# A change to a kernel

A Trainium2 kernel in raw Bass. Each change is traced through the code before it is run; then its result is given, and at the end why.

## The inputs

From the reference program:

~~~python
kernel_name = 'mk_adj_preln_d2_adj_r2_764b65'
~~~

The reference program's inputs, by name, type and shape:

~~~text
x: float32 [16, 512, 256]
adj: float32 [16, 512, 512]
L0_gnn_W1: float32 [512, 256]
L0_gnn_b1: float32 [512]
L0_gnn_gamma: float32 [512]
L0_gnn_beta: float32 [512]
L0_gnn_W2: float32 [256, 512]
L0_gnn_b2: float32 [256]
L1_gnn_Wv: float32 [256, 256]
L1_gnn_bv: float32 [256]
L1_gnn_aw: float32 [512, 1]
L1_gnn_ab: float32 [1]
L1_gnn_Wk: float32 [3, 256, 256]
L1_gnn_bk: float32 [3, 256]
~~~

## The kernel

This version passes the check below. Parts that the changes do not touch are left out, as marked.

~~~python
from contextlib import ExitStack
import math
import concourse.bass as bass
from concourse import mybir
P = 128
F32 = mybir.dt.float32
F32R = mybir.dt.float32r
I32 = mybir.dt.int32
ALU = mybir.AluOpType
ACT = mybir.ActivationFunctionType
FIRST_WAIT = 13
EPS_LN = 1e-5
EPS_ROW = 1e-12
SLOPE = 0.2
MID = (1.0 + SLOPE) / 2
ARM = (1.0 - SLOPE) / 2
class Step:
    def __init__(self, k4, par, k=None, batches=None):
        self.k4 = k4
        self.par = par
        self.k = k
        have = (lambda d: True) if k is None else (lambda d: 0 <= k + d < batches)
        self.here, self.prev, self.prev2, self.next, self.next2 = (have(d) for d in (0, -1, -2, 1, 2))
def at(s, ahead, tile=3):
    return s.k4 + (4 * ahead + tile + 1)
# ... lines 26 to 29 left out
def wait(eng, sem, value):
    if not isinstance(value, int) or value > 0:
        eng.wait_ge(sem, value)
def run_steps(eng, batches, body, setup=None):
    last = batches - 2
# ... lines 35 to 45 left out
def build(nc, x, adj, adj_t, w1_t, b1, gamma, beta, w2_t, b2, wv_t, bv, aw, ab, wk, bk, out):
    NB, C, D = x.shape
    HID = w1_t.shape[1]
    TI = C // P
    TD = D // P
    TH = HID // P
    assert (TI, TD, TH) == (4, 2, 4) and NB % 2 == 0
    D2 = D + 2
    WX = D2 + 2 * D
    with ExitStack() as ctx:
        def sb(name, shape, dt):
            return ctx.enter_context(nc.sbuf_tensor(name, [P] + shape, dt))
        def sem(name):
            return ctx.enter_context(nc.semaphore(name))
        ps0 = ctx.enter_context(nc.psum_tensor("ps0", [P, 4, 512], F32))
        ps1 = ctx.enter_context(nc.psum_tensor("ps1", [P, 4, 512], F32))
# ... lines 62 to 67 left out
        h_f = sb("h_f", [TI, D], F32)
        h_hi = sb("h_hi", [TI, D2], F32R)
        h_lo = sb("h_lo", [TI, D], F32R)
# ... lines 71 to 76 left out
        g_f = xl
# ... lines 78 to 86 left out
        e_sb = sb("e_sb", [TI, C], F32)
# ... lines 88 to 90 left out
        st_x = sb("st_x", [8, 6], F32)
        mv_x = sb("mv_x", [8, 2], F32)
        v_x = sb("v_x", [8], F32)
        minus_half = sb("minus_half", [8], F32)
        rs_x = sb("rs_x", [8], F32)
        nb_x = sb("nb_x", [8], F32)
# ... lines 97 to 101 left out
        landed_0 = sb("landed_0", [1], F32)
        landed_1 = sb("landed_1", [1], F32)
        be_cnt = sb("be_cnt", [TI], F32)
        be = sb("be", [2, TI], F32)
# ... lines 106 to 114 left out
        w1_hi = sb("w1_hi", [TD, HID], F32R)
        w1_lo = sb("w1_lo", [TD, HID], F32R)
        w2_hi = sb("w2_hi", [TH, D], F32R)
        w2_lo = sb("w2_lo", [TH, D], F32R)
        wk_hi = sb("wk_hi", [TD, WX], F32R)
        wk_lo = sb("wk_lo", [TD, WX], F32R)
# ... lines 121 to 124 left out
        c0_row = sb("c0_row", [D], F32)
        gam_c = sb("gam_c", [TH], F32)
        bet_c = sb("bet_c", [TH], F32)
        aw_c = sb("aw_c", [TD, 2], F32)
        bv_c = sb("bv_c", [TD], F32)
        ab_c = sb("ab_c", [1], F32)
# ... lines 131 to 137 stand in the diff
        bk_f = x1[:, 0, 0:3, :]
        beta_f = g_f[:, :, 0:P]
        bv_f = g_f[:, 0:TD, P:2 * P]
        ones_f = x1[:, 1, 2, 0:P]
        inv_f = hw[:, 0:P]
        gam_f = adjt_sb[:, 1, 0, :].rearrange("p (a b) -> p a b", b=P)
# ... lines 144 to 150 left out
        su_ones, su_pool, su_rows, su_pe, su_c = (sem(n) for n in ("su_ones", "su_pool", "su_rows", "su_pe", "su_c"))
        su_w2, su_wk = sem("su_w2"), sem("su_wk")
        su_w1hi, su_w2hi, su_wkhi = (sem(n) for n in ("su_w1hi", "su_w2hi", "su_wkhi"))
        su_w1lo, su_w2lo, su_wklo = (sem(n) for n in ("su_w1lo", "su_w2lo", "su_wklo"))
        pe_m, pe_u, pe_z, pe_nt, pe_y, pe_g, pe_o = (
            sem(n) for n in ("pe_m", "pe_u", "pe_z", "pe_nt", "pe_y", "pe_g", "pe_o"))
        pe_xt, pe_y2, pe_si, pe_y10, pe_p, pe_v = (
            sem(n) for n in ("pe_xt", "pe_y2", "pe_si", "pe_y10", "pe_p", "pe_v"))
        ac_hf, ac_m, ac_u, ac_relu, ac_nt, ac_y, ac_g = (
            sem(n) for n in ("ac_hf", "ac_m", "ac_u", "ac_relu", "ac_nt", "ac_y", "ac_g"))
        ac_xl, ac_v, ac_xt, ac_y2, ac_abs, ac_er, ac_exp, ac_a, ac_y10, ac_p = (
            sem(n) for n in ("ac_xl", "ac_v", "ac_xt", "ac_y2", "ac_abs", "ac_er", "ac_exp", "ac_a", "ac_y10", "ac_p"))
        po_xb, h_hi_made, h_lo_made, po_skip, po_out, po_y0, po_plo, po_glo = (
            sem(n) for n in ("po_xb", "h_hi_made", "h_lo_made", "po_skip", "po_out", "po_y0",
                             "po_plo", "po_glo"))
        dv_inc, dv_inct, dv_hw, dv_a, dv_alo = (sem(n) for n in ("dv_inc", "dv_inct", "dv_hw", "dv_a", "dv_alo"))
        dv_bec, dv_be, dv_mlo, dv_ulo, dv_dn, dv_z, dv_ntlo, dv_ylo, dv_g, dv_x1 = (
            sem(n) for n in ("dv_bec", "dv_be", "dv_mlo", "dv_ulo", "dv_dn", "dv_z", "dv_ntlo",
                             "dv_ylo", "dv_g", "dv_x1"))
        dv_stx, dv_st1, dv_mvx, po_rsx, dv_nbx, dv_str, dv_mvr, po_rsr, po_vx, po_vr, su_half = (
            sem(n) for n in ("dv_stx", "dv_st1", "dv_mvx", "po_rsx", "dv_nbx", "dv_str", "dv_mvr", "po_rsr",
# ... lines 172 to 178 left out
        def f32(ap):
            return ap.bitcast(F32)
# ... lines 181 to 195 left out
        def _(sp):
# ... lines 197 to 269 left out
        def _(pool):
# ... lines 271 to 289 left out
            def rs_of_x(s):
                lo_t, hi_t = (0 if s.next else TI), (2 * TI if s.prev else TI)
                wait(pool, dv_mvx, at(s, 1))
                pool.tensor_scalar(v_x[:, lo_t:hi_t], mv_x[:, lo_t:hi_t, 1], EPS_LN, 1.0, ALU.add,
                                   ALU.mult).then_inc(po_vx, 4)
                wait(pool, po_vx, at(s, 1))
                pool.tensor_tensor(rs_x[:, lo_t:hi_t], v_x[:, lo_t:hi_t], minus_half[:, lo_t:hi_t],
                                   ALU.pow).then_inc(po_rsx, 4)
            def h_hi_of(s, t):
                pool.tensor_scalar(h_hi[:, t, 0:D], h_f[:, t, :], 1.0, 0.0, ALU.mult,
                                   ALU.add).then_inc(h_hi_made, 1)
            def h_lo_of(s, t):
                wait(pool, h_hi_made, at(s, 1, t))
                pool.tensor_tensor(h_lo[:, t, :], h_f[:, t, :], f32(h_hi[:, t, 0:D]),
                                   ALU.subtract).then_inc(h_lo_made, 1)
            def skip_of(s, t):
                o = 1 - s.par
                wait(pool, ac_hf, at(s, 1, t))
                wait(pool, po_xb, at(s, 1, t))
                pool.tensor_tensor(skip[:, o, t, :], skip[:, o, t, :], h_f[:, t, :],
                                   ALU.add).then_inc(po_skip, 1)
            def y0_of(s):
                for t in range(TI):
                    wait(pool, ac_y10, at(s, -1, t))
                    pool.tensor_tensor(y10[:, t, D:], y10[:, t, D:], bk_row[:, :], ALU.add).then_inc(po_y0, 1)
            def h_parts(s):
                if s.next:
                    wait(pool, pe_m, at(s, 0))
                    for t in range(TI):
                        skip_of(s, t)
                        h_hi_of(s, t)
                        h_lo_of(s, t)
            def step(s):
                q, o = s.par, 1 - s.par
                if s.k == -1:
                    pool.wait_ge(su_half, 1)
                    rs_of_pair(s, 0)
                    rs_of_pair(s, 2)
# ... lines 328 to 333 stand in the diff
                    wait(pool, ld_x, dma_at(s, 0))
                    wait(pool, dv_x1, at(s, -1))
                    for c in range(TI):
                        pool.tensor_tensor(skip[:, o, c, :], xin[:, c, :], b2_row[:, :], ALU.add).then_inc(po_xb, 1)
                if s.k not in (-1, 0):
                    h_parts(s)
                if s.prev2 and s.prev:
                    for t in range(TI - 1):
                        wait(pool, ac_v, at(s, -2, t))
                        pool.tensor_tensor(x1[:, q, t, :], y10[:, t, D:], x1[:, q, t, :], ALU.add).then_inc(po_out, 1)
                if s.here:
                    wait(pool, dv_mvr, at(s, 0))
                    pool.tensor_scalar(v_r[:, :], mv_r[:, :, 1], EPS_LN, 1.0, ALU.add, ALU.mult).then_inc(po_vr, 4)
                    wait(pool, po_vr, at(s, 0))
                    pool.tensor_tensor(rs_r[:, :], v_r[:, :], minus_half[:, 0:TI], ALU.pow).then_inc(po_rsr, 4)
                if s.prev2 and s.prev:
                    for t in range(TI - 1, TI):
                        wait(pool, ac_v, at(s, -2, t))
                        pool.tensor_tensor(x1[:, q, t, :], y10[:, t, D:], x1[:, q, t, :], ALU.add).then_inc(po_out, 1)
                if s.k == 0:
                    rs_of_x(s)
                    wait(pool, pe_m, at(s, 0))
# ... lines 356 to 362 stand in the diff
                if s.here and s.next:
                    for t in range(TI):
                        wait(pool, ac_g, at(s, 0, t))
                        pool.tensor_tensor(g_lo[:, t, :], g_f[:, t, :], f32(g_hi[:, t, :]),
                                           ALU.subtract).then_inc(po_glo, 1)
                if s.k == 0:
                    pool.wait_ge(dv_inct, 2 * TI)
# ... lines 370 to 372 left out
                    wait(pool, dv_x1, at(s, 0))
                    for d in range(TD):
                        pool.tensor_tensor(wk_lo[:, d, :], wk_f[:, d, :], f32(wk_hi[:, d, :]),
                                           ALU.subtract).then_inc(su_wklo, 1)
                if s.prev:
                    for t in range(TI):
                        wait(pool, ac_p, at(s, -1, t))
                        pool.tensor_tensor(p_lo[:, t, :], y10[:, t, 0:D], f32(p_hi[:, t, :]),
                                           ALU.subtract).then_inc(po_plo, 1)
                if s.prev and not s.here:
                    y0_of(s)
                if s.here and not s.next:
                    for h in range(2):
                        pair = slice(TI + 2 * h, TI + 2 * h + 2)
                        pool.wait_ge(dv_vx, h + 1)
# ... lines 388 to 394 stand in the diff
                    pool.tensor_tensor(skip[:, 0, c, :], xin[:, c, :], b2_row[:, :], ALU.add).then_inc(po_xb, 1)
                for c in range(TI):
                    pool.wait_ge(po_xb, c + 1)
                    pool.wait_ge(ac_hf, c + 1)
                    pool.tensor_tensor(skip[:, 0, c, :], skip[:, 0, c, :], h_f[:, c, :],
                                       ALU.add).then_inc(po_skip, 1)
                pool.wait_ge(ld_w, 16 * n_w)
                for c in range(TD):
                    last = pool.tensor_scalar(bv_f[:, c, :], ones_f, bv_c[:, c:c + 1], 0.0, ALU.mult, ALU.add)
                last.then_inc(su_rows, 1)
                pool.tensor_tensor(bk_row[:, :], bk_f[:, 0, :], bk_f[:, 1, :], ALU.add).then_inc(su_rows, 1)
                pool.wait_ge(su_rows, 2)
                pool.tensor_tensor(bk_row[:, :], bk_row[:, :], bk_f[:, 2, :], ALU.add).then_inc(su_rows, 1)
                pool.wait_ge(su_rows, 3)
            run_steps(pool, NB, step, setup)
        @block.scalar
        def _(act):
# ... lines 412 to 415 left out
            act.dma_start(ab_c[:, :], rows(ab, 1)).then_inc(ld_w, 16)
# ... lines 417 to 420 left out
            for c in range(TH):
                last = act.activation(gam_f[:, c, :], inv_f, ACT.Copy, scale=gam_c[:, c:c + 1])
            last.then_inc(su_gb, 1)
            for c in range(TH):
                last = act.activation(beta_f[:, c, :], ones_f, ACT.Copy, scale=bet_c[:, c:c + 1])
            last.then_inc(su_gb, 1)
            def step(s):
                q, o = s.par, 1 - s.par
                if s.here:
                    for d in range(TD):
                        wait(act, pe_u, at(s, 0, 2 * d + 1))
                        act.activation(part_a[:, d, :], ps0[:, d, :], ACT.Copy).then_inc(ac_u, 2)
                def x_of(t):
                    if s.prev:
# ... lines 435 to 441 stand in the diff
                                       scale=rs_x[:, TI + t:TI + t + 1]).then_inc(ac_xl, 1)
                def relu(t):
                    if s.here:
                        wait(act, dv_z, at(s, 0, t))
                        act.activation(r_sb[:, t, :], r_sb[:, t, :], ACT.Relu).then_inc(ac_relu, 1)
                def xt_of(t):
                    if s.prev:
                        wait(act, pe_xt, at(s, -1, 2 * t + 1))
                        act.activation(xt_hi[:, t * 512:(t + 1) * 512], ps0[:, t, :], ACT.Copy).then_inc(ac_xt, 2)
                def h_of(t):
                    if s.next:
                        if s.k == -1 and t % 2 == 0:
                            wait(act, dv_nbx, at(s, 1, t + 1))
                        elif t == 0:
                            wait(act, dv_nbx, at(s, 1))
                            wait(act, po_skip, at(s, 0))
                            wait(act, h_lo_made, at(s, 0))
                        act.activation(h_f[:, t, :], xin[:, t, :], ACT.Relu, bias=nb_x[:, t:t + 1],
                                       scale=rs_x[:, t:t + 1]).then_inc(ac_hf, 1)
                def relu_v(t):
                    if s.prev2 and s.prev:
                        wait(act, dv_v, at(s, -2, t))
                        act.activation(y10[:, t, D:], y10[:, t, D:], ACT.Relu).then_inc(ac_v, 1)
                def y2_of(t):
# ... lines 466 to 508 stand in the diff
                            wait(act, pe_si, at(s, -1))
                            wait(act, dv_sj, at(s, -1))
                            wait(act, dv_alo, at(s, -2))
                        bank = (t + 2) % 4
                        act.activation(e_sb[:, t, :], ps1[:, 0, :], ACT.Abs, bias=sj[:, bank:bank + 1]).then_inc(ac_abs, 1)
                def exp(t):
                    if s.prev:
                        wait(act, ac_abs, at(s, -1, t))
                        bank = (t + 2) % 4
                        act.activation(e_sb[:, t, :], e_sb[:, t, :], ACT.Exp, bias=sj_mid[:, bank:bank + 1],
                                       scale=ARM).then_inc(ac_exp, 1)
                def eps_of_rows():
                    if s.prev:
                        for h in range(2):
                            act.activation(er[:, 2 * h:2 * h + 2], si[:, 2 - 2 * h:4 - 2 * h], ACT.Exp,
                                           bias=ln_eps[:, :], scale=-MID).then_inc(ac_er, 2)
                def y10_out(t):
                    if s.prev:
# ... lines 527 to 530 left out
                        act.activation(y10[:, t, :], ps1[:, (t + 1) % 4, :], ACT.Copy).then_inc(ac_y10, 1)
                def nt_hi(t):
                    if s.here:
                        wait(act, pe_nt, at(s, 0, t))
                        act.activation(part_a[:, t, :], ps0[:, t, :], ACT.Copy).then_inc(ac_nt, 1)
                def hi_of_a(t):
                    if s.prev:
                        wait(act, dv_a, at(s, -1, t))
                        act.activation(a_hi[:, t, :], e_sb[:, t, :], ACT.Copy).then_inc(ac_a, 1)
# ... lines 540 to 631 left out
        def _(pe):
# ... lines 633 to 659 left out
            def step(s):
# ... lines 661 to 676 left out
                def v_tile(s, t, ps):
                    if s.prev2:
                        for j in range(TI):
                            if t == 0:
                                wait(pe, po_plo, at(s, -2, j))
                            mm(ps[:, t, 0:D], a_hi[:, j, col(t)], p_hi[:, j, :], j == 0, False)
                            mm(ps[:, t, 0:D], a_hi[:, j, col(t)], p_lo[:, j, :], False, False)
                        for j in range(TI):
                            last = mm(ps[:, t, 0:D], a_lo[:, j, col(t)], p_hi[:, j, :], False, j == TI - 1)
                        last.then_inc(pe_v, 1)
# ... lines 687 to 716 left out
                if s.here:
                    for t in range(TI):
                        if s.k == 0 and t == 2:
                            mean_of_gamma()
                        for d in range(TD):
# ... lines 722 to 727 left out
                            u_hi, u_lo = part_a[:, d, col(t)], part_a[:, TD + d, col(t)]
# ... lines 729 to 901 left out
        def _(dve):
            def step(s):
                q, o = s.par, 1 - s.par
                def stats_x(t, ahead):
                    if s.next2 if ahead == 2 else s.next:
                        if s.k == -1:
                            dve.wait_ge(ld_x0[t // 2], 16)
                        elif t == 0:
                            wait(dve, ld_x, dma_at(s, ahead - 1))
                        dve.bn_stats(st_x[:, t, :], xin[:, t, :]).then_inc(dv_stx, 1)
                def sums(t, s=s):
                    if s.next:
                        if t == 0:
                            wait(dve, ld_wr, dma_at(s, 1))
                        wait(dve, dv_hw, at(s, 1, t - 1))
                        wait(dve, dv_inc, at(s, 1, t))
                        dve.scalar_tensor_tensor(hw[:, :], f32(inc[:, 1 - s.par, t, :]), 1.0, w_row[:, :], ALU.mult,
                                                 ALU.mult, accum_out=dn_t[:, 0, t:t + 1]).then_inc(dv_hw, 1)
# ... lines 920 to 931 left out
                def u_lo(d, s=s):
                    if s.here:
                        wait(dve, ac_u, at(s, 0, 2 * d + 1))
                        dve.tensor_tensor(part_a[:, TD + d, :], ps0[:, d, :], f32(part_a[:, d, :]),
                                          ALU.subtract).then_inc(dv_ulo, 2)
                def v_tile(t):
                    if s.prev2 and (s.here or not s.prev or t > 1):
                        v_out(s, t, ps1)
                def v_out(s, t, ps):
                    if s.prev2:
# ... lines 942 to 946 left out
                        if not s.prev:
                            dve.wait_ge(dv_v, at(s, -2, t))
                            dve.scalar_tensor_tensor(x1[:, q, t, :], y10[:, t, D:], 0.0, x1[:, q, t, :],
                                                     ALU.max, ALU.add).then_inc(dv_out, 1)
                def lo_of_xt(t):
                    if s.prev:
                        wait(dve, ac_xt, at(s, -1, 2 * t + 1))
                        dve.tensor_tensor(xt_lo[:, t * 512:(t + 1) * 512], ps0[:, t, :],
                                          f32(xt_hi[:, t * 512:(t + 1) * 512]), ALU.subtract).then_inc(dv_xtlo, 2)
                def means_of_x(lo_t, hi_t):
                    wait(dve, dv_stx, at(s, 1, hi_t - 1))
                    dve.memset(landed_0[:, :], 0.0)
                    for t in range(lo_t, hi_t):
                        last = dve.bn_aggr(mv_x[:, t, :], st_x[:, t, :])
                    last.then_inc(dv_mvx, hi_t - lo_t)
                def shift_of_x(lo_t, hi_t):
                    wait(dve, po_rsx, at(s, 1, hi_t - 1))
                    dve.scalar_tensor_tensor(nb_x[:, lo_t:hi_t], mv_x[:, lo_t:hi_t, 0], -1.0, rs_x[:, lo_t:hi_t],
                                             ALU.mult, ALU.mult).then_inc(dv_nbx, hi_t - lo_t)
                def norm_x():
                    lo_t, hi_t = (0 if s.next else TI), (2 * TI if s.prev else TI)
                    if s.next:
                        dve.wait_ge(dv_stx, at(s, 1))
                    if s.prev:
                        dve.wait_ge(dv_st1, at(s, -1))
                    dve.memset(landed_0[:, :], 0.0)
                    for t in range(lo_t, hi_t):
                        last = dve.bn_aggr(mv_x[:, t, :], st_x[:, t, :])
                    last.then_inc(dv_mvx, 4)
                    for _ in range(6):
                        yield
                    dve.wait_ge(po_rsx, at(s, 1))
                    dve.scalar_tensor_tensor(nb_x[:, lo_t:hi_t], mv_x[:, lo_t:hi_t, 0], -1.0, rs_x[:, lo_t:hi_t],
                                             ALU.mult, ALU.mult).then_inc(dv_nbx, 4)
                    yield
                def norm_r():
                    dve.wait_ge(dv_str, at(s, 0))
                    dve.memset(landed_1[:, :], 0.0)
                    for t in range(TI):
                        last = dve.bn_aggr(mv_r[:, t, :], st_r[:, t, :])
# ... lines 987 to 1003 stand in the diff
                    if s.here:
                        if t == 0:
                            wait(dve, pe_nt, at(s, -1))
                            dve.wait_ge(dv_dn, at(s, 0))
                        wait(dve, pe_z, at(s, 0, t))
                        dve.scalar_tensor_tensor(r_sb[:, t, :], ps0[:, t, :], dn[:, t:t + 1], b1_row[:, :],
                                                 ALU.mult, ALU.add).then_inc(dv_z, 1)
                def stats_r(t):
                    if s.here:
                        wait(dve, ac_relu, at(s, 0, t))
                        dve.bn_stats(st_r[:, t, :], r_sb[:, t, :]).then_inc(dv_str, 1)
                def lo_of_y2(t):
                    if s.prev:
                        wait(dve, ac_y2, at(s, -1, t))
                        dve.tensor_tensor(y2_lo[:, t, :], ps0[:, (t + 2) % 4, 0:D], f32(y2_hi[:, t, 0:D]),
                                          ALU.subtract).then_inc(dv_y2lo, 1)
                def lo_of_nt(t):
                    if s.here:
                        wait(dve, ac_nt, at(s, 0, t))
                        dve.tensor_tensor(part_b[:, t, :], ps0[:, t, :], f32(part_a[:, t, :]),
                                          ALU.subtract).then_inc(dv_ntlo, 1)
                def mult_a(t):
                    if s.prev:
                        wait(dve, ac_exp, at(s, -1, t))
                        dve.tensor_tensor(e_sb[:, t, :], e_sb[:, t, :], adjt_sb[:, o, t, :],
                                          ALU.mult).then_inc(dv_a, 1)
                def lo_of_a(t):
                    if s.prev:
                        wait(dve, ac_a, at(s, -1, t))
                        dve.tensor_tensor(a_lo[:, t, :], e_sb[:, t, :], f32(a_hi[:, t, :]),
                                          ALU.subtract).then_inc(dv_alo, 1)
                def y_lo(t):
                    if s.here:
# ... lines 1037 to 1039 left out
                        dve.scalar_tensor_tensor(part_a[:, t, D:], ps1[:, (t + 1) % 4, 0:D], rs_r[:, t:t + 1],
                                                 f32(part_a[:, t, 0:D]), ALU.mult,
                                                 ALU.subtract).then_inc(dv_ylo, 1)
                def be_tile(t):
                    if s.next:
# ... lines 1045 to 1048 left out
                        dve.reciprocal(be[:, o, t:t + 1], be_cnt[:, t:t + 1]).then_inc(dv_be, 1)
                def m_lo(t):
                    if s.next:
                        wait(dve, ac_m, at(s, 1, t))
                        dve.scalar_tensor_tensor(part_b[:, t, D:], ps0[:, t, 0:D], be[:, o, t:t + 1],
                                                 f32(part_b[:, t, 0:D]), ALU.mult, ALU.subtract).then_inc(dv_mlo, 1)
# ... lines 1055 to 1063 left out
                def row_sums(tiles, made):
                    dve.wait_ge(ac_er, at(s, -1))
                    dve.tensor_tensor(ri_t[:, tiles], ps0[:, tiles, D], er[:, tiles], ALU.add).then_inc(dv_ric, made)
                def p_tile(t):
                    dve.scalar_tensor_tensor(y10[:, t, 0:D], ps0[:, t, 0:D], ri[:, o, t:t + 1], y10[:, t, 0:D],
                                             ALU.mult, ALU.add).then_inc(dv_p, 1)
                def p_out():
                    wait(dve, pe_p, at(s, -1))
                    row_sums(slice(0, TI), 4)
                    dve.wait_ge(dv_ric, at(s, -1))
                    dve.reciprocal(ri[:, o, :], ri_t[:, :]).then_inc(dv_ri, 4)
                    wait(dve, ac_y10, at(s, -1))
# ... lines 1076 to 1087 stand in the diff
                    dve.tensor_scalar(inct[:, o], adjt_sb[:, o], 0.0, None, ALU.not_equal).then_inc(dv_inct, 4)
                def var_of_x1(h):
                    pair = slice(TI + 2 * h, TI + 2 * h + 2)
                    dve.wait_ge(dv_st1, at(s, 0, 2 * h + 1))
                    for t in range(TI + 2 * h, TI + 2 * h + 2):
                        last = dve.bn_aggr(mv_x[:, t, :], st_x[:, t, :])
                    last.then_inc(dv_mvx, 2)
                    dve.wait_ge(dv_mvx, at(s, 2, 2 * h + 1))
                    dve.tensor_scalar(v_x[:, pair], mv_x[:, pair, 1], EPS_LN, 1.0, ALU.add,
                                      ALU.mult).then_inc(dv_vx, 1)
                def x1_tile(t):
                    if t == 0:
                        wait(dve, st_out, dma_at(s, -2))
                        wait(dve, po_skip, at(s, 0))
                    wait(dve, pe_o, at(s, 0, t))
                    dve.scalar_tensor_tensor(x1[:, q, t, :], ps1[:, (t + 1) % 4, 0:D], dn[:, t:t + 1],
                                             skip[:, q, t, :], ALU.mult, ALU.add).then_inc(dv_x1, 1)
                def stats_x1(t):
                    dve.wait_ge(dv_x1, at(s, 0, t))
                    dve.bn_stats(st_x[:, TI + t, :], x1[:, q, t, :]).then_inc(dv_st1, 1)
                def x1_out():
                    x1_tile(0)
                    for t in range(1, TI):
                        x1_tile(t)
                        stats_x1(t - 1)
                        if t == 2 and not s.next:
                            var_of_x1(0)
# ... lines 1115 to 1126 stand in the diff
                                          ALU.not_equal).then_inc(dv_inct, 1)
                    stats_x(0, 1)
                    stats_x(1, 1)
                    means_of_x(0, 2)
                    stats_x(2, 1)
                    stats_x(3, 1)
                    means_of_x(2, 4)
                    shift_of_x(0, 2)
                    incidence(0)
                    shift_of_x(2, 4)
                    h_lo_of(0)
                    incidence(1)
                    h_lo_of(1)
                    incidence(2)
                    h_lo_of(2)
                    h_lo_of(3)
# ... lines 1143 to 1147 left out
                    dve.reciprocal(be[:, o, :], be_cnt[:, :]).then_inc(dv_be, 4)
# ... lines 1149 to 1156 left out
                    sums(0)
                    sums(1)
                def w1_lo_of(d):
                    dve.wait_ge(su_w1hi, d + 1)
                    dve.tensor_tensor(w1_lo[:, d, :], w1_f[:, d, :], f32(w1_hi[:, d, :]),
                                      ALU.subtract).then_inc(su_w1lo, 1)
                def first_step():
                    opening = Step(-4, 1, -1, NB)
                    u_lo(0)
                    w1_lo_of(0)
                    w1_lo_of(1)
                    u_lo(1)
                    sums(2, opening)
                    sums(3, opening)
                    sign_of_total()
                    safe_total()
                    inverse_total()
                    dn_of_total()
                    dve.wait_ge(ld_w, 16 * n_w)
# ... lines 1176 to 1182 stand in the diff
                    last.then_inc(su_w2, 1)
                    z_tile(2)
                    stats_r(0)
                    z_tile(3)
                    stats_r(1)
                    dve.wait_ge(su_w2hi, 1)
                    dve.tensor_tensor(w2_lo[:, :, :], w2_c[:, :, :], f32(w2_hi[:, :, :]), ALU.subtract).then_inc(su_w2lo, 1)
# ... lines 1190 to 1192 left out
                    stats_r(2)
                    lo_of_nt(1)
                    stats_r(3)
                    for _ in norm_r():
                        pass
                    lo_of_nt(2)
                    for t in range(TI):
                        stats_x(t, 1)
                    means_of_x(0, TI)
                    lo_of_nt(3)
                    y_lo(0)
# ... lines 1204 to 1229 stand in the diff
                if s.k == 0:
# ... lines 1231 to 1237 stand in the diff
                        pair = slice(TI + 2 * h, TI + 2 * h + 2)
                        dve.wait_ge(po_rsx, at(s, 1, 2 * h + 1))
                        dve.scalar_tensor_tensor(nb_x[:, pair], mv_x[:, pair, 0], -1.0, rs_x[:, pair], ALU.mult,
                                                 ALU.mult).then_inc(dv_nbx, 2)
                        if h == 0:
                            v_out(s, 1, ps0)
                def opening_of_steps():
                    next(chain, None)
                    incidence(0)
                    next(chain, None)
                    incidence(1)
                    next(chain, None)
                    if s.here:
                        sign_of_total()
                    next(chain, None)
                    u_lo(0)
                    next(chain, None)
                    if s.here:
                        safe_total()
                    next(chain, None)
                    u_lo(1)
                    next(chain, None)
                    if s.here:
                        inverse_total()
                    next(chain, None)
                    sums(0)
                    if s.here:
                        dn_of_total()
                    for _ in chain:
                        pass
                    v_tile(0)
# ... lines 1269 to 1311 stand in the diff
                        dve.wait_ge(dv_a, at(s, -1, t))
                        dve.tensor_scalar(a_hi[:, t, :], e_sb[:, t, :], 1.0, 0.0, ALU.mult,
                                          ALU.add).then_inc(dv_ahi, 1)
                        dve.wait_ge(dv_ahi, t + 1)
                        dve.tensor_tensor(a_lo[:, t, :], e_sb[:, t, :], f32(a_hi[:, t, :]),
                                          ALU.subtract).then_inc(dv_alo, 1)
# ... lines 1318 to 1321 left out
                if s.here:
                    sums(1)
# ... lines 1324 to 1403 left out
~~~

## The check

Each version is built for the chip and then run in the instruction-level simulator with its race detector on. The run must end, and the outputs must be finite and agree with the reference within bounds. A version can fail by a data race, a semaphore race, a deadlock, NaN or inf, wrong values, a read of memory that it has not written, or a refusal by the build. The simulator fills memory that was never written with NaN and refuses most reads of bytes that still belong to an earlier tile.

## Change 1, to the kernel above

~~~diff
--- before.py
+++ after.py
@@ -131,7 +131,7 @@
         c_e = sb("c_e", [1], F32)
         w1_f = e_sb[:, 0:TD, :]
         w2_f = e_sb[:, TD:, :].rearrange("p a (b n) -> p (a b) n", n=D)
-        w2_c = h_f
+        w2_c = e_sb[:, 0:TD, :].rearrange("p a (b n) -> p (a b) n", n=D)
         wk_f = y10[:, :, :].rearrange("p (a b) n -> p a (b n)", a=TD)[:, :, 0:WX]
         wv_f = x1[:, 1, 0:TD, :]
         adj_late = r_sb[:, 0:2, :]
@@ -328,6 +328,15 @@
                     for t in range(TI):
                         pool.wait_ge(ac_hf, t + 1)
                         h_hi_of(s, t)
+                elif s.k == 1:
+                    for lo_t, made in ((TI, 1), (0, 3)):
+                        part = slice(lo_t, lo_t + TI)
+                        wait(pool, dv_mvx, at(s, 1, made))
+                        pool.tensor_scalar(v_x[:, part], mv_x[:, part, 1], EPS_LN, 1.0, ALU.add,
+                                           ALU.mult).then_inc(po_vx, 2)
+                        wait(pool, po_vx, at(s, 1, made))
+                        pool.tensor_tensor(rs_x[:, part], v_x[:, part], minus_half[:, part],
+                                           ALU.pow).then_inc(po_rsx, 2)
                 elif s.k != 0 and (s.next or s.here):
                     rs_of_x(s)
                 if s.next and s.k != -1:
@@ -356,7 +365,6 @@
                     for t in range(TI):
                         pool.wait_ge(ac_hf, TI + t + 1)
                         h_hi_of(s, t)
-                        h_lo_of(s, t)
                 if s.prev and s.here:
                     wait(pool, dv_alo, at(s, -1))
                     y0_of(s)
@@ -388,7 +396,7 @@
                         pool.tensor_tensor(rs_x[:, pair], v_x[:, pair], minus_half[:, pair],
                                            ALU.pow).then_inc(po_rsx, 2)
             def setup():
-                pool.wait_ge(dv_inct, TI)
+                pool.wait_ge(dv_dn, TI)
                 pool.wait_ge(ld_b2, 16)
                 for c in range(TI):
                     pool.wait_ge(ld_x0[c // 2], 16)
@@ -435,7 +443,7 @@
                         if not s.here:
                             wait(act, dv_nbx, at(s, 1, t))
                         elif t == 0:
-                            wait(act, dv_nbx, at(s, 1))
+                            wait(act, dv_nbx, at(s, 1, 1 if s.k == 1 else 3))
                         if t == 0:
                             wait(act, *glo(s, -1))
                         act.activation(xl[:, t, :], x1[:, o, t, :], ACT.Relu, bias=nb_x[:, TI + t:TI + t + 1],
@@ -466,43 +474,60 @@
                     if s.prev:
                         wait(act, pe_y2, at(s, -1, t))
                         act.activation(y2_hi[:, t, 0:D], ps0[:, (t + 2) % 4, 0:D], ACT.Copy).then_inc(ac_y2, 1)
-                x_of(0)
-                x_of(1)
-                x_of(2)
-                x_of(3)
-                if s.k != 0:
-                    h_of(0)
-                relu(0)
-                if s.k != 0:
-                    h_of(1)
-                relu(1)
-                if s.k != 0:
-                    h_of(2)
+                def second_step_to_scores():
+                    for t in range(TI):
+                        x_of(t)
+                    relu(0)
+                    relu(1)
+                    xt_of(0)
+                    xt_of(1)
+                    relu(2)
+                    relu(3)
+                    for t in range(TI):
+                        y2_of(t)
+                        h_of(t)
+                def to_scores():
+                    x_of(0)
+                    x_of(1)
+                    x_of(2)
+                    x_of(3)
+                    if s.k != 0:
+                        h_of(0)
+                    relu(0)
+                    if s.k != 0:
+                        h_of(1)
+                    relu(1)
+                    if s.k != 0:
+                        h_of(2)
+                    else:
+                        act.wait_ge(su_w2, 1)
+                        act.activation(w2_hi[:, :, :], w2_c[:, :, :], ACT.Copy).then_inc(su_w2hi, 1)
+                    relu(2)
+                    xt_of(0)
+                    relu(3)
+                    xt_of(1)
+                    if s.k == 0:
+                        act.wait_ge(su_pe, 1)
+                        act.activation(c_e[:, :], ps1[:, 2, 0:1], ACT.Identity, bias=ab_c[:, :]).then_inc(su_c, 1)
+                        act.activation(c0_row[:, :], ps1[:, 0, 0:D], ACT.Copy).then_inc(su_c, 1)
+                        act.activation(wk_f[:, :, D:D2], ps1[:, 1, 0:2 * TD].rearrange("p (a b) -> p a b", a=TD),
+                                       ACT.Copy).then_inc(su_wk, 1)
+                        act.wait_ge(su_c, 1)
+                        act.activation(c_e[:, :], ps1[:, 2, 1:2], ACT.Identity, bias=c_e[:, :]).then_inc(su_c, 1)
+                    if s.k != 0:
+                        h_of(3)
+                    relu_v(0)
+                    relu_v(1)
+                    y2_of(0)
+                    y2_of(1)
+                    relu_v(2)
+                    y2_of(2)
+                    relu_v(3)
+                    y2_of(3)
+                if s.k == 1:
+                    second_step_to_scores()
                 else:
-                    act.wait_ge(su_w2, 1)
-                    act.activation(w2_hi[:, :, :], w2_c[:, :, :], ACT.Copy).then_inc(su_w2hi, 1)
-                relu(2)
-                xt_of(0)
-                relu(3)
-                xt_of(1)
-                if s.k == 0:
-                    act.wait_ge(su_pe, 1)
-                    act.activation(c_e[:, :], ps1[:, 2, 0:1], ACT.Identity, bias=ab_c[:, :]).then_inc(su_c, 1)
-                    act.activation(c0_row[:, :], ps1[:, 0, 0:D], ACT.Copy).then_inc(su_c, 1)
-                    act.activation(wk_f[:, :, D:D2], ps1[:, 1, 0:2 * TD].rearrange("p (a b) -> p a b", a=TD),
-                                   ACT.Copy).then_inc(su_wk, 1)
-                    act.wait_ge(su_c, 1)
-                    act.activation(c_e[:, :], ps1[:, 2, 1:2], ACT.Identity, bias=c_e[:, :]).then_inc(su_c, 1)
-                if s.k != 0:
-                    h_of(3)
-                relu_v(0)
-                relu_v(1)
-                y2_of(0)
-                y2_of(1)
-                relu_v(2)
-                y2_of(2)
-                relu_v(3)
-                y2_of(3)
+                    to_scores()
                 def spread(t):
                     if s.prev:
                         if t == 0:
@@ -987,17 +1012,17 @@
                     last.then_inc(dv_mvr, 4)
                     yield
                 total, pos, neg, safe, inv = (dn_t[:, n, :] for n in range(5))
-                def sign_of_total():
+                def sign_of_total(s=s):
                     dve.wait_ge(dv_hw, at(s, 0))
                     dve.tensor_scalar(pos, total, 0.0, None, ALU.is_gt)
                     dve.tensor_scalar(neg, total, 0.0, None, ALU.is_le).then_inc(dv_dnt[0], 4)
-                def safe_total():
+                def safe_total(s=s):
                     dve.wait_ge(dv_dnt[0], at(s, 0))
                     dve.scalar_tensor_tensor(safe, total, 0.0, neg, ALU.max, ALU.add).then_inc(dv_dnt[1], 4)
-                def inverse_total():
+                def inverse_total(s=s):
                     dve.wait_ge(dv_dnt[1], at(s, 0))
                     dve.reciprocal(inv, safe).then_inc(dv_dnt[2], 4)
-                def dn_of_total():
+                def dn_of_total(s=s):
                     dve.wait_ge(dv_dnt[2], at(s, 0))
                     dve.tensor_tensor(dn[:, :], inv, pos, ALU.mult).then_inc(dv_dn, 4)
                 def z_tile(t):
@@ -1076,12 +1101,14 @@
                     dve.wait_ge(dv_ri, at(s, -1))
                     for t in range(TI):
                         p_tile(t)
+                def g_tile(t):
+                    wait(dve, pe_g, at(s, 0, t))
+                    dve.scalar_tensor_tensor(g_f[:, t, :], ps1[:, (t + 1) % 4, 0:D], be[:, q, t:t + 1],
+                                             c0_row[:, :], ALU.mult, ALU.add).then_inc(dv_g, 1)
                 def g_out():
                     wait(dve, pe_xt, at(s, -1))
                     for t in range(TI):
-                        wait(dve, pe_g, at(s, 0, t))
-                        dve.scalar_tensor_tensor(g_f[:, t, :], ps1[:, (t + 1) % 4, 0:D], be[:, q, t:t + 1],
-                                                 c0_row[:, :], ALU.mult, ALU.add).then_inc(dv_g, 1)
+                        g_tile(t)
                 def inct_of():
                     wait(dve, ld_at, dma_at(s, 0))
                     wait(dve, pe_o, at(s, -1))
@@ -1115,12 +1142,12 @@
                     stats_x1(TI - 1)
                     if not s.next:
                         var_of_x1(1)
+                def h_lo_of(t):
+                    wait(dve, ac_hf, at(s, 1, t))
+                    wait(dve, h_hi_made, at(s, 1, t))
+                    dve.tensor_tensor(h_lo[:, t, :], h_f[:, t, :], f32(h_hi[:, t, 0:D]),
+                                      ALU.subtract).then_inc(h_lo_made, 1)
                 def first_loads():
-                    def h_lo_of(t):
-                        wait(dve, ac_hf, at(s, 1, t))
-                        wait(dve, h_hi_made, at(s, 1, t))
-                        dve.tensor_tensor(h_lo[:, t, :], h_f[:, t, :], f32(h_hi[:, t, 0:D]),
-                                          ALU.subtract).then_inc(h_lo_made, 1)
                     def inct_tile(t):
                         dve.wait_ge(ld_at0[t], 16)
                         dve.tensor_scalar(inct[:, o, t, :], adjt_sb[:, o, t, :], 0.0, None,
@@ -1176,7 +1203,7 @@
                     z_tile(0)
                     z_tile(1)
                     dve.wait_ge(su_gam, 1)
-                    dve.wait_ge(po_skip, TI)
+                    dve.wait_ge(su_w1lo, TD)
                     for c in range(TH):
                         last = dve.scalar_tensor_tensor(w2_c[:, c, :], w2_f[:, c, :], gam_c[:, c:c + 1],
                                                         ps1[:, 3, 0:D], ALU.mult, ALU.subtract)
@@ -1204,26 +1231,41 @@
                     incidence(2)
                     y_lo(1)
                     y_lo(2)
+                    shift_of_x(0, TI)
                     y_lo(3)
-                    shift_of_x(0, TI)
                     incidence(3)
                     dve.wait_ge(su_c, 3)
-                    g_out()
+                    g_tile(0)
+                    h_lo_of(0)
+                    g_tile(1)
+                    h_lo_of(1)
+                    g_tile(2)
+                    h_lo_of(2)
+                    h_lo_of(3)
+                    g_tile(3)
                     sums(0)
                     sums(1)
                     inct_of()
                     m_parts()
                     sums(2)
                     sums(3)
+                    second = Step(4, 1, 1, NB)
+                    sign_of_total(second)
+                    stats_x(0, 2)
+                    safe_total(second)
+                    stats_x(1, 2)
+                    inverse_total(second)
+                    stats_x(2, 2)
+                    stats_x(3, 2)
                     for t in range(TI):
                         x1_tile(t)
-                    second = Step(4, 1, 1, NB)
+                    wait(dve, dv_x1, at(s, 0))
+                    dn_of_total(second)
                     u_lo(0, second)
-                    for t in range(TI):
+                    stats_x1(0)
+                    u_lo(1, second)
+                    for t in range(1, TI):
                         stats_x1(t)
-                    u_lo(1, second)
-                    for t in range(TI):
-                        stats_x(t, 2)
                 if s.k == -1:
                     first_loads()
                     return
@@ -1231,7 +1273,7 @@
                     first_step()
                     return
                 chain = iter(())
-                if s.next or s.here:
+                if (s.next or s.here) and s.k != 1:
                     chain = norm_x()
                 elif s.prev:
                     for h in range(2):
@@ -1269,43 +1311,67 @@
                     z_tile(0)
                     v_tile(1)
                     z_tile(1)
-                def opening_of_second():
-                    next(chain)
-                    sign_of_total()
-                    safe_total()
-                    inverse_total()
-                    dn_of_total()
+                def second_step_to_y2():
+                    dve.wait_ge(dv_st1, at(s, -1))
+                    dve.memset(landed_0[:, :], 0.0)
+                    for t in range(TI, 2 * TI):
+                        last = dve.bn_aggr(mv_x[:, t, :], st_x[:, t, :])
+                    last.then_inc(dv_mvx, 2)
+                    for t in range(TI):
+                        last = dve.bn_aggr(mv_x[:, t, :], st_x[:, t, :])
+                    last.then_inc(dv_mvx, 2)
                     z_tile(0)
-                    for _ in chain:
-                        pass
+                    shift_of_part(slice(TI, 2 * TI), 1)
                     z_tile(1)
+                    stats_r(0)
+                    z_tile(2)
+                    shift_of_part(slice(0, TI), 3)
+                    z_tile(3)
+                    lo_of_xt(0)
+                    lo_of_xt(1)
                     incidence(0)
+                    stats_r(1)
+                    lo_of_y2(0)
+                    stats_r(2)
+                    lo_of_y2(1)
                     incidence(1)
-                    sums(0)
+                    lo_of_y2(2)
+                    stats_r(3)
+                    lo_of_y2(3)
+                def shift_of_part(part, made):
+                    wait(dve, po_rsx, at(s, 1, made))
+                    dve.scalar_tensor_tensor(nb_x[:, part], mv_x[:, part, 0], -1.0, rs_x[:, part],
+                                             ALU.mult, ALU.mult).then_inc(dv_nbx, 2)
+                def to_y2():
+                    opening_of_steps()
+                    stats_r(0)
+                    z_tile(2)
+                    stats_r(1)
+                    z_tile(3)
+                    stats_r(2)
+                    lo_of_xt(0)
+                    stats_r(3)
+                    if s.here:
+                        for _ in norm_r():
+                            pass
+                    lo_of_xt(1)
+                    v_tile(2)
+                    v_tile(3)
+                    for t in range(TI):
+                        lo_of_y2(t)
                 if s.k == 1:
-                    opening_of_second()
+                    second_step_to_y2()
                 else:
-                    opening_of_steps()
-                stats_r(0)
-                z_tile(2)
-                stats_r(1)
-                z_tile(3)
-                stats_r(2)
-                lo_of_xt(0)
-                stats_r(3)
-                if s.here:
-                    for _ in norm_r():
-                        pass
-                lo_of_xt(1)
-                v_tile(2)
-                v_tile(3)
-                for t in range(TI):
-                    lo_of_y2(t)
+                    to_y2()
                 if s.prev:
                     dve.tensor_copy(si[:, :], ps0[:, :, D + 1]).then_inc(dv_si, 4)
                     dve.tensor_scalar(sj[:, :], ps0[:, :, D], c_e[:, 0:1], None, ALU.add)
                     dve.tensor_scalar(sj_mid[:, :], ps0[:, :, D], c_e[:, 0:1], MID, ALU.add,
                                       ALU.mult).then_inc(dv_sj, 4)
+                if s.k == 1:
+                    for _ in norm_r():
+                        pass
+                    sums(0)
                 def last_scores():
                     for t in range(2):
                         mult_a(t)
~~~

### Trace

1. The hunks, in order.
 - `w2_c` moves from `h_f` to `e_sb[:, 0:TD, :]`, the bytes of `w1_f`.
 - Pool at `s.k == 1`: `rs_of_x` becomes two parts, tiles 4 to 7 then 0 to 3. It waits on `dv_mvx` and adds 2 and 2 to `po_vx` and `po_rsx`.
 - Pool at `s.k == 0`: `h_lo_of` is dropped.
 - Pool `setup`: the wait on `dv_inct` becomes a wait on `dv_dn`.
 - ACT `x_of`: the `dv_nbx` threshold for k = 1 is lowered.
 - ACT: a separate order for k = 1, with the old order kept in `to_scores`.
 - DVE: the totals helpers take `s`; `g_tile` is split out; `h_lo_of` is lifted out of `first_loads`; the `w2_c` wait is `su_w1lo` in place of `po_skip`; the tail of `first_step` is reordered.
 - DVE: the condition that picks `chain` gains `and s.k != 1`.
 - DVE: `second_step_to_y2` replaces `opening_of_second` at k = 1.

2. `w2_c`. The slice [2, 512] rearranges to [4, 256], the shape the loop over TH = 4 indexes. Could it overwrite `w1_f` while that is still being read? `w1_lo_of` waits `su_w1hi` and then reads `w1_f`, and `dve.wait_ge(su_w1lo, TD)` comes before the first write, so both splits are done. `w2_f` occupies the other half of `e_sb`. The dropped `po_skip` wait protected `h_f` from this write, and `w2_c` no longer touches `h_f`.

3. Pool `setup` on `dv_dn`. In `first_step`, `dn_of_total()` raises `dv_dn` to 4 after `u_lo` and the sums. `setup` itself waits `ac_hf`, which needs Pool's `rs_of_pair` from step -1, so it runs after that step. Whether PE needs `su_rows` before its `pe_u` is decided in left-out lines, so no finding rests on that.

4. `h_lo` in step 0. `h_lo_of(t)` with k4 = 0 waits `ac_hf` and `h_hi_made` at 5 + t. Pool still runs `h_hi_of` there, behind `wait(pool, pe_m, at(s, 0))` = 4, so PE has finished with the earlier `h_lo`. `h_lo_made` goes 4 to 8 on DVE. Pool adds again only in step 1, after `pe_m` 8, so the two incrementing engines stay apart. ACT's order of `h_of` against the g splits is left out.

5. `dn` in step 0. `sign_of_total(second)` waits `dv_hw` at 4 + 4 = 8, which `sums(3)` reaches. `dn_of_total(second)` overwrites `dn` after `wait(dve, dv_x1, at(s, 0))` = 4, so the four `x1_tile` reads have completed. `dv_dn` becomes 8, the value `z_tile` asks for at k = 1.

6. Semaphore levels entering k = 1 (k4 = 4). `dv_mvx`: 2 + 2 at step -1 and 4 at step 0, making 8. `po_rsx`: pairs totalling 4 at step -1 and 4 from `rs_of_x` at step 0, making 8. `dv_nbx` is likewise 8. The new Pool code waits `dv_mvx` at `at(s, 1, 1)` = 4 + 4 + 2 = 10, raises `po_rsx` to 10, then waits for 12. `shift_of_part` waits for 10 and 12, and ACT's `x_of` waits `dv_nbx` 10. These numbers agree with one another if `second_step_to_y2` is reached.

7. `second_step_to_y2` has no wait on `dv_stx`. Could `bn_aggr` read `st_x` tiles 0 to 3 too soon? `stats_x(3, 2)` is issued ahead of `stats_x1(0)`, and `dve.wait_ge(dv_st1, at(s, -1))` = 4 covers all four `stats_x1`. The Trainium skill's VectorE page measured stale reads where a same-engine read directly follows the write with no semaphore, and says that a semaphore or one intervening instruction removes them; its PSUM page calls VectorE's queue strict FIFO. A later instruction's increment is waited for here, with several instructions in between.

8. Is `second_step_to_y2` reached at all? The code ahead of it on DVE is
 `chain = iter(())`
 `if (s.next or s.here) and s.k != 1:` → `chain = norm_x()`
 `elif s.prev:` → `for h in range(2):`.
At k = 1 the first condition is now False. `s.prev` is `have(-1)`, that is 0 <= 0 < NB, which is True. So the `elif` body runs at k = 1. Before the change, k = 1 had `s.here` True and took `norm_x()`; the `elif` served only the closing step, with neither `next` nor `here`.

9. The body is not a generator; its instructions are emitted at once, ahead of the later `if s.k == 1: second_step_to_y2()`. For h = 0 it emits `dve.wait_ge(po_rsx, at(s, 1, 2 * h + 1))`, which is `at(s, 1, 1)` = 10. `po_rsx` stands at 8 by step 6.

10. Who can raise `po_rsx` to 10? Only Pool's k = 1 branch: `wait(pool, dv_mvx, at(s, 1, made))` with made = 1, so `dv_mvx` >= 10, then `v_x`, then `rs_x` with `then_inc(po_rsx, 2)`. `dv_mvx` stands at 8. The next increments of it are the `last.then_inc(dv_mvx, 2)` lines in `second_step_to_y2`, which lie behind the DVE wait on the same queue. DVE waits for Pool and Pool waits for DVE.

11. Could another increment break the cycle? `norm_x` is never made at k = 1. `means_of_x` runs only in steps -1 and 0, and `var_of_x1` only under `not s.next`. Pool's `rs_of_x` is bypassed by the new `elif s.k == 1`. None of them can supply the missing 2. The unrolled k = 1 step does exist: `s.k == 1` already selected `opening_of_second`, and `Step(4, 1, 1, NB)` names it.

12. Would anything else fail first? Steps -1 and 0 show consistent counts in the printed lines. ACT's k = 1 order would also block, at `x_of(0)` on `dv_nbx` 10, as a consequence. `v_out(s, 1, ps0)` inside the branch does nothing, since `s.prev2` is False at k = 1.

13. Weighing. The wait in step 9 is unconditional and unsatisfiable on every schedule, because the new clause on the `if` sends the second step into the closing step's `elif`. The uncertainties in steps 3 and 4 would also be stalls. The forecast is a deadlock at DVE's k = 1 wait on `po_rsx` >= 10 against Pool's wait on `dv_mvx` >= 10.

Verdict before the run: it deadlocks (chance of passing: 3 in 100).

### Result

The version deadlocked.

~~~text
DeadlockException: Deadlock detected!
simulate(): machine quiescent with 5 timeline(s) still parked — deadlock:
  Core 0: DVE waits for PL, PL waits for DVE.
  The program has branches, so an instruction said to be still to come may never run.
  Core 0: DVE is stuck at I-4423 (EventSemaphore, just before kernel.py:1282): po_rsx (Sem191) is 8 and must be >= 10. PL I-317 (TensorTensor, kernel.py:338) would add 2, but comes 3 instructions after I-314, where PL is stuck; 7 more instructions would add to it.
  Core 0: PL is stuck at I-314 (EventSemaphore, just before kernel.py:335): dv_mvx (Sem190) is 8 and must be >= 10. DVE I-4432 (BNStatsAggregate, kernel.py:1318) would add 2, but comes 8 instructions after I-4423, where DVE is stuck; 7 more instructions would add to it.
  Core 0: ACT is stuck at I-818 (EventSemaphore, just before kernel.py:449): dv_nbx (Sem192) is 8 and must be >= 10. DVE I-4424 (TensorScalarPtr, kernel.py:1282) would add 2, but comes 1 instruction after I-4423, where DVE is stuck; 9 more instructions would add to it.
  Core 0: SP is stuck at I-93 (EventSemaphore, just before kernel.py:231): ac_hf (Sem148) is 8 and must be >= 12. ACT I-840 (Activation, kernel.py:467) would add 1, but comes 15 instructions after I-818, where ACT is stuck; 15 more instructions would add to it.
  Core 0: PE is stuck at I-1906 (EventSemaphore, just before kernel.py:772): ac_xl (Sem155) is 0 and must be >= 4. ACT I-819 (Activation, kernel.py:449) would add 1, but comes 1 instruction after I-818, where ACT is stuck; 23 more instructions would add to it.
~~~

## Trying a fix

Steps 8 to 10 found this fault: DVE's wait for `po_rsx` >= 10 at kernel.py:1282 is the `elif s.prev:` body at k = 1, ahead of the `dv_mvx` increment Pool needs. The repair must exclude k = 1 there too, since `second_step_to_y2` already makes those shifts.

~~~diff
--- before.py
+++ after.py
@@ -1276,5 +1276,5 @@
                 if (s.next or s.here) and s.k != 1:
                     chain = norm_x()
-                elif s.prev:
+                elif s.prev and s.k != 1:
                     for h in range(2):
                         pair = slice(TI + 2 * h, TI + 2 * h + 2)
~~~

At k = 1 `chain` stays empty, so DVE reaches its `bn_aggr` groups: `dv_mvx` goes to 10 and 12, Pool follows with `po_rsx`, and the two `shift_of_part` calls raise `dv_nbx` to 10 and 12. The closing step still takes the `elif`. The risk is a second fault in the new k = 1 order, which has never run past this wait; PE's order and its bank reuse are left out. The printed counts agree, so a pass is likelier. Chance of passing: 80 in 100.

The patched version passed the check.

The pass confirms that with k = 1 kept out of the `elif`, DVE gets past the wait and the step -1 to second-step order holds in the simulator; the patched version was not run on a chip. The patch cures the fault: it takes away shifts that `shift_of_part` makes anyway, and adds no wait. It gives up no part of the change, and the closing step still takes the branch.

## Why change 1 failed

A wait can be met only by increments that do not stand behind a wait that needs the waiter's own later work. Here each engine's increment stands behind its own stuck wait; the code and the message show this. Before the change k = 1 took `norm_x()`, so the closing step alone reached the `elif`. A chip would hang too; the Trainium skill's page on hangs lists unsatisfiable semaphore waits as a cause (not run).

The trace in hindsight. The forecast was right. Steps 8 to 10 decided it: the `elif` taken at k = 1, then 10 against 8 on both semaphores, exactly the values in the message. Step 12's side effect, ACT blocked on `dv_nbx` 10, is also confirmed.

Steps 3 and 4 left PE's need for `su_rows` and ACT's order of `h_of` against the g splits open, because those lines are left out. The patched version keeps both edits and passes, so neither fails the check; that settles nothing about a chip.

To carry over. When a clause is added to an `if` to exempt one step, evaluate the following `elif` for that step. If its body emits waits directly, follow each wait to its increments, and through the waits that stand before those on other engines. None of the increments that it needs may depend on work later on the waiter's own queue.
